# A change to a kernel

A Trainium2 kernel in raw Bass. Each change is traced through the code before it is run; then its result is given, and at the end why.

## The inputs

From the reference program:

~~~python
kernel_name = 'mk_adaln_attn_ffn_d4_seqx_r8_e0e7a2'
~~~

The reference program's inputs, by name, type and shape:

~~~text
x: float32 [2, 512, 128]
cond_64: float32 [2, 64]
fside_16xSxS_0: float32 [16, 512, 512]
mask_BxS_bf1: bool [2, 512]
mask_BxS_bk0: bool [2, 512]
L0_cond_g_norm: float32 [128]
L0_cond_Wq: float32 [128, 1024]
L0_cond_Wkv: float32 [128, 128]
L0_cond_q_scale: float32 [64]
L0_cond_k_scale: float32 [64]
L0_cond_null_attn_bias: float32 [16]
L0_cond_w0: float32 [1, 128]
L0_cond_b0: float32 [128]
L0_cond_g0: float32 [128]
L0_cond_w1: float32 [128, 128]
L0_cond_b1: float32 [128]
L0_cond_g1: float32 [128]
L0_cond_w2: float32 [128, 16]
L0_cond_b2: float32 [16]
L0_cond_Wout: float32 [1024, 128]
L0_cond_g_out: float32 [128]
L0_attn_Wq: float32 [128, 128]
L0_attn_Wk: float32 [128, 128]
L0_attn_Wv: float32 [128, 128]
L0_attn_Wo: float32 [128, 128]
L0_attn_rel: float32 [16, 129]
L0_attn_ln_gamma: float32 [128]
L0_attn_ln_beta: float32 [128]
L0_cond2_g_in: float32 [128]
L0_cond2_null_attn_bias: float32 [16]
L0_cond2_Wq: float32 [128, 1024]
L0_cond2_Wkv: float32 [128, 128]
L0_cond2_Wo: float32 [1024, 128]
L0_cond2_g_out: float32 [128]
L0_ffn_gate_weight: float32 [8, 128]
L0_ffn_gate_up_proj: float32 [8, 256, 128]
L0_ffn_down_proj: float32 [8, 128, 128]
L0_ffn_similarity_matrix: float32 [8, 8]
L1_cond_wt: float32 [8, 128]
L1_cond_wg: float32 [8, 64]
L1_cond_w_gate: float32 [8, 128, 64]
L1_cond_w_up: float32 [8, 128, 64]
L1_cond_w_down: float32 [8, 64, 128]
L1_cond_sw_gate: float32 [128, 128]
L1_cond_sw_up: float32 [128, 128]
L1_cond_sw_down: float32 [128, 128]
L1_attn_w_qkv: float32 [128, 384]
L1_attn_proj_matrix: float32 [16, 8, 32]
L1_attn_w_out: float32 [128, 128]
L1_attn_b_out: float32 [128]
L1_cond2_g_in: float32 [128]
L1_cond2_null_attn_bias: float32 [16]
L1_cond2_Wq: float32 [128, 1024]
L1_cond2_Wkv: float32 [128, 128]
L1_cond2_Wo: float32 [1024, 128]
L1_cond2_g_out: float32 [128]
L1_ffn_W1: float32 [128, 512]
L1_ffn_b1: float32 [512]
L1_ffn_quantum_phases: float32 [512]
L1_ffn_quantum_weights_real: float32 [512]
L1_ffn_quantum_weights_imag: float32 [512]
L1_ffn_W2: float32 [512, 128]
L1_ffn_b2: float32 [128]
L2_cond_wt: float32 [8, 128]
L2_cond_wg: float32 [8, 64]
L2_cond_w_gate: float32 [8, 128, 64]
L2_cond_w_up: float32 [8, 128, 64]
L2_cond_w_down: float32 [8, 64, 128]
L2_cond_sw_gate: float32 [128, 128]
L2_cond_sw_up: float32 [128, 128]
L2_cond_sw_down: float32 [128, 128]
L2_attn_Wq: float32 [128, 128]
L2_attn_bq: float32 [128]
L2_attn_Wk: float32 [128, 16]
L2_attn_bk: float32 [16]
L2_attn_Wv: float32 [128, 16]
L2_attn_bv: float32 [16]
L2_attn_Wo: float32 [128, 128]
L2_attn_bo: float32 [128]
L2_cond2_wt: float32 [8, 128]
L2_cond2_wg: float32 [8, 64]
L2_cond2_w_gate: float32 [8, 128, 64]
L2_cond2_w_up: float32 [8, 128, 64]
L2_cond2_w_down: float32 [8, 64, 128]
L2_cond2_sw_gate: float32 [128, 128]
L2_cond2_sw_up: float32 [128, 128]
L2_cond2_sw_down: float32 [128, 128]
L2_ffn_Wr: float32 [8, 128]
L2_ffn_br: float32 [8]
L2_ffn_W1: float32 [8, 512, 128]
L2_ffn_b1: float32 [8, 512]
L2_ffn_W2: float32 [8, 128, 512]
L2_ffn_b2: float32 [8, 128]
L3_cond_wt: float32 [8, 128]
L3_cond_wg: float32 [8, 64]
L3_cond_w_gate: float32 [8, 128, 64]
L3_cond_w_up: float32 [8, 128, 64]
L3_cond_w_down: float32 [8, 64, 128]
L3_cond_sw_gate: float32 [128, 128]
L3_cond_sw_up: float32 [128, 128]
L3_cond_sw_down: float32 [128, 128]
L3_attn_Wq: float32 [4, 128, 128]
L3_attn_Wk: float32 [4, 128, 128]
L3_attn_Wv: float32 [4, 128, 128]
L3_attn_Wo: float32 [4, 128, 128]
L3_attn_bo: float32 [4, 128]
L3_attn_ln1_g: float32 [4, 128]
L3_attn_ln1_b: float32 [4, 128]
L3_attn_W1: float32 [4, 128, 512]
L3_attn_b1: float32 [4, 512]
L3_attn_W2: float32 [4, 512, 128]
L3_attn_b2: float32 [4, 128]
L3_attn_ln2_g: float32 [4, 128]
L3_attn_ln2_b: float32 [4, 128]
L3_cond2_g_norm: float32 [128]
L3_cond2_Wq: float32 [128, 1024]
L3_cond2_Wkv: float32 [128, 128]
L3_cond2_q_scale: float32 [64]
L3_cond2_k_scale: float32 [64]
L3_cond2_null_attn_bias: float32 [16]
L3_cond2_w0: float32 [1, 128]
L3_cond2_b0: float32 [128]
L3_cond2_g0: float32 [128]
L3_cond2_w1: float32 [128, 128]
L3_cond2_b1: float32 [128]
L3_cond2_g1: float32 [128]
L3_cond2_w2: float32 [128, 16]
L3_cond2_b2: float32 [16]
L3_cond2_Wout: float32 [1024, 128]
L3_cond2_g_out: float32 [128]
L3_ffn_router_w: float32 [128, 8]
L3_ffn_router_b: float32 [8]
L3_ffn_w1: float32 [8, 128, 512]
L3_ffn_b1: float32 [8, 512]
L3_ffn_w2: float32 [8, 512, 128]
L3_ffn_b2: float32 [8, 128]
~~~

## The kernel

This version passes the check below. Parts that the changes do not touch are left out, as marked.

~~~python
from contextlib import ExitStack
import concourse.bass as bass
from concourse import mybir
F32 = mybir.dt.float32
BF16 = mybir.dt.bfloat16
I32 = mybir.dt.int32
U8 = mybir.dt.uint8
ALU = mybir.AluOpType
ACT = mybir.ActivationFunctionType
AX = mybir.AxisListType
P = 128
B, N, D = 2, 512, 128
TOK = B * N
NT = TOK // P
TPB = N // P
HEADS = 16
DH = 64
# ... lines 18 to 25 left out
        self.eng, self.sem, self.n = eng, sem, 0
    def __call__(self, ins, wait=True):
# ... lines 28 to 33 left out
class Stage:
# ... lines 35 to 37 left out
    def sb(self, name, shape, dt=F32):
        return self.ctx.enter_context(self.nc.sbuf_tensor(f"{self.name}_{name}", shape, dt))
    def ps(self, name, shape, dt=F32):
        return self.ctx.enter_context(self.nc.psum_tensor(f"{self.name}_{name}", shape, dt))
    def sem(self, name):
        s = self.nc.alloc_semaphore(f"{self.name}_{name}")
        self.sems.append(s)
        return s
# ... lines 46 to 49 left out
    def wait_ahead(self, sp, ahead):
        if ahead:
            sp.wait_ge(self.ahead_in, 16 * len(ahead))
# ... lines 53 to 65 left out
def dram_view(ap, offset, pattern):
    return bass.AP(tensor=ap.tensor, offset=offset, ap=pattern)
# ... lines 68 to 77 left out
def layer_norm(nc, name, src, dst, gain, shift=None, dst_cols=None, ident=None, tiles=NT, silu=False, ahead=()):
    only_cols = dst is None
    with Stage(nc, name) as st:
# ... lines 81 to 95 left out
        def _(sp):
# ... lines 97 to 103 left out
            st.wait_ahead(sp, ahead)
# ... lines 105 to 195 left out
def add_columns(nc, name, cols, rows, ident, add=True):
# ... lines 197 to 215 left out
def shared_kv(nc, name, xn_cols, wkv, null_kv, kT, k_null, v_rows, v_null, ident, k_gain=None, q_gain=None):
    with Stage(nc, name) as st:
# ... lines 218 to 270 left out
        def _(dve):
# ... lines 272 to 277 left out
            link(dve.tensor_copy(v_rows[:, :, :], kv[:, :, DH:2 * DH]), wait=False)
# ... lines 279 to 309 left out
def plain_queries(nc, name, x_cols, w, qT, groups, scale=1.0):
# ... lines 311 to 335 left out
def unit_queries(nc, name, xn_cols, wq, scale, rq, qT, ident):
    W = TPB * HEADS
    with Stage(nc, name) as st:
# ... lines 339 to 345 left out
        q_ready, q_read, sq_ready, sq_read, nrm_ready, root_ready, chain, scaled, turned_ready, t_dve, t_act = (
# ... lines 347 to 350 left out
        def _(pe):
            def turn(t):
                pe.wait_ge(scaled, t + 1)
                if t >= 2:
                    pe.wait_ge(t_dve, t - 1)
                    pe.wait_ge(t_act, t - 1)
# ... lines 357 to 370 left out
        def _(act):
# ... lines 372 to 374 left out
            for t in range(NT):
# ... lines 376 to 379 left out
                act.activation(raw[:, t, :], q[:, t % 2, :], ACT.Copy).then_inc(q_read, 1)
# ... lines 381 to 383 left out
            for t in range(NT):
                act.wait_ge(turned_ready, t + 1)
                act.activation(qT[:, 4:8, t * P:(t + 1) * P], turned[:, t % 2, 1, :].rearrange("p (h q) -> p h q", q=P),
                               ACT.Copy).then_inc(t_act, 1)
        @block.vector
        def _(dve):
# ... lines 390 to 407 left out
            def scale_rows(t):
                x = raw[:, t, :].rearrange("p (h d) -> p h d", h=HEADS)
                dve.wait_ge(q_read, t + 1)
                dve.tensor_tensor(x, x, rq[:, t, :].unsqueeze(2).to_broadcast([P, HEADS, DH]), ALU.mult)\
                    .then_inc(scaled, 1)
            def copy_turned(t):
                dve.wait_ge(turned_ready, t + 1)
                dve.tensor_copy(qT[:, 0:4, t * P:(t + 1) * P],
                                turned[:, t % 2, 0, :].rearrange("p (h q) -> p h q", q=P)).then_inc(t_dve, 1)
# ... lines 417 to 429 left out
            for t in range(TPB, NT):
                scale_rows(t)
                copy_turned(t - 2)
            copy_turned(NT - 2)
            copy_turned(NT - 1)
TILES = (3, 0, 2, 1)
BIG = 3.0e38
class TurnTable:
    def __init__(self, steps):
        self.place, self.engine, self.count, self.freed = {}, {}, {}, []
        self.done = [{"dve": 0, "act": 0}]
        for i in range(steps + TPB):
            if 2 <= i < steps + 2:
# ... lines 443 to 450 stand in the diff
        self.place[block], self.engine[block], self.count[block] = len(self.freed), engine, now[engine]
        self.freed.append((engine, now[engine]))
        self.done.append(now)
    def copied(self, s):
        last = max(self.place[s, qt, heads[0]] for qt in range(TPB) for heads in head_groups(qt))
# ... lines 456 to 462 stand in the diff
    UNITS = PAIRS * B
    STEPS = UNITS * TPB
    turns = TurnTable(STEPS)
    with Stage(nc, name) as st:
        bias = st.sb("bias", [P, 4, TPB, N]) if side is not None else None
        S = st.sb("S", [P, 2, TPB, 2, N + 1])
        PT = st.sb("PT", [P, 2, 2, TPB, N])
# ... lines 470 to 485 stand in the diff
            return s // B, s % B
        def rows(pair, h):
            first = span * ((2 * pair + h) % per)
            return slice(first, first + span)
        def group(pair):
            return 2 * pair // per
        def step(i):
            return i // TPB, TILES[i % TPB]
# ... lines 494 to 509 stand in the diff
            def causal(pair):
                for h in range(2):
                    pool.wait_ge(bias_in[pair % 2 * 2 + h], 16 * TPB * (pair // 2 + 1))
                    diagonal = bias[:, pair % 2 * 2 + h, :, N - P:N]
                    pool.affine_select(out=diagonal, in_=diagonal, compare_op=ALU.is_ge, fill=NEG, base=0,
                                       pattern=[[0, TPB], [-1, P]], channel_multiplier=1).then_inc(bias_ready, 1)
            def null_column(s):
                pair, b = unit(s)
                if s >= 2:
                    pool.wait_ge(probs, 2 * TPB * (s - 1))
                    pool.wait_ge(weighed, s - 1)
                pool.tensor_copy(S[:, s % 2, :, :, 0], nnull[:, b * TPB:(b + 1) * TPB, 2 * pair:2 * pair + 2])\
# ... lines 522 to 535 stand in the diff
            if null:
# ... lines 537 to 543 stand in the diff
                        null_column(s + 2)
                if side is not None and s % B == B - 1 and s // B + 2 < PAIRS:
                    causal(s // B + 2)
        @block.tensor
        def _(pe):
            def scores(i):
                s, qt = step(i)
                pair, b = unit(s)
                n = (qt + 1) * P
                if i >= 2:
                    pe.wait_ge(negated, 2 * (i - 1))
                if mask is not None:
                    for h in range(2):
                        pe.matmul(psS[:, i % 2 * 2 + h, 0:n], C.sel[rows(pair, h), :],
                                  mask[rows(pair, h), b * N:b * N + n], start=True, stop=False, skip_group_check=True)
                for h in range(2):
                    r = rows(pair, h)
                    keys = kT[r, b * N:b * N + n] if len(kT.shape) == 2 else kT[r, group(pair), b * N:b * N + n]
                    pe.matmul(psS[:, i % 2 * 2 + h, 0:n], qT[r, group(pair), b * N + qt * P:b * N + (qt + 1) * P],
                              keys, start=mask is None, stop=True, skip_group_check=True,
                              tile_position=(r.start, 0)).then_inc(s_out, 1)
            def bank(block):
                n = turns.place[block]
                if n >= 3:
                    engine, count = turns.freed[n - 3]
                    pe.wait_ge(t_in[engine], count)
                return n % 3
            def turn(i):
                s, qt = step(i)
                pe.wait_ge(probs, 2 * i + 2)
                for heads in head_groups(qt):
                    k, col = bank((s, qt, heads[0])), 0
                    for h in heads:
                        for kb in range(qt + 1):
                            last = pe.transpose(psT[:, k, col:col + P], S[:, s % 2, qt, h, 1 + kb * P:1 + (kb + 1) * P],
# ... lines 579 to 590 stand in the diff
                    for engine, count in turns.copied(s).items():
                        pe.wait_ge(t_in[engine], count)
                    if s >= 1:
                        pe.wait_ge(o_in, s)
                for kb in blocks:
                    for h in range(2):
                        r = rows(pair, h)
                        stationary = v[:, b * TPB + kb, :] if len(v.shape) == 3 else v[:, b * TPB + kb, 2 * pair + h, :]
                        last = pe.matmul(psO[r, kb * P:N], stationary, PT[:, s % 2, h, kb, kb * P:N],
                                         start=kb == 0, stop=kb == TPB - 1, skip_group_check=True,
                                         tile_position=(0, r.start))
                if TPB - 1 in blocks:
                    last.then_inc(pv_out, 1)
            for i in range(STEPS + 2 * TPB):
                if i < STEPS:
                    scores(i)
# ... lines 607 to 613 stand in the diff
        @block.scalar
        def _(act):
            def exps(i, h):
                s, qt = step(i)
                if null:
                    act.wait_ge(nulls_in, s + 1)
                act.wait_ge(negated, 2 * i + h + 1)
                x = S[:, s % 2, qt, h, 1 - null:1 + (qt + 1) * P]
                act.activation(x, x, ACT.Exp, bias=nmax[:, s % 2, qt, h:h + 1], scale=-1.0,
                               accum_out=rsum[:, s % 2, qt, h:h + 1]).then_inc(probs, 1)
            def copy_turned(i):
                s, qt = step(i)
                for heads in head_groups(qt):
                    block = s, qt, heads[0]
                    if turns.engine[block] == "act":
                        act.wait_ge(t_out, turns.place[block] + 1)
                        if s >= 2:
                            act.wait_ge(pv_out, s - 1)
                        k, h, m = turns.place[block] % 3, heads[0], len(heads)
# ... lines 633 to 644 stand in the diff
                    exps(i, 0)
                if 2 <= i < STEPS + 2:
# ... lines 647 to 654 stand in the diff
                s, qt = step(i)
                pair, b = unit(s)
                n, head = (qt + 1) * P, 2 * pair + h
                if side is not None:
                    dve.wait_ge(bias_ready, head + 1)
                dve.wait_ge(s_out, 2 * i + h + 1)
                add = toeplitz[:, head, N - n:N] if side is None else bias[:, pair % 2 * 2 + h, qt, N - n:N]
                dve.tensor_tensor_reduce(out=S[:, s % 2, qt, h, 1:1 + n], in0=psS[:, i % 2 * 2 + h, 0:n], in1=add,
                                         scale=-1.0, scalar=nnull[:, b * TPB + qt, head:head + 1] if null else BIG,
                                         op0=ALU.add, op1=ALU.min, accum_out=nmax[:, s % 2, qt, h:h + 1])\
                    .then_inc(negated, 1)
            def copy_turned(i):
                s, qt = step(i)
                for heads in head_groups(qt):
                    block = s, qt, heads[0]
                    if turns.engine[block] == "dve":
                        dve.wait_ge(t_out, turns.place[block] + 1)
                        if s >= 2:
                            dve.wait_ge(pv_out, s - 1)
                        k, h, m = turns.place[block] % 3, heads[0], len(heads)
                        dve.tensor_copy(PT[:, s % 2, h:h + m, 0:qt + 1, qt * P:(qt + 1) * P],
                                        psT[:, k, 0:m * (qt + 1) * P].rearrange("p (h k q) -> p h k q", h=m, q=P))\
                            .then_inc(t_dve, 1)
            def invert(s):
                dve.wait_ge(probs, 2 * TPB * (s + 1))
                dve.reciprocal(rinv[:, s % 2, :, :], rsum[:, s % 2, :, :]).then_inc(inv, 1)
# ... lines 681 to 687 stand in the diff
            for i in range(STEPS + 2 * TPB):
                if i < STEPS:
                    negate(i, 0)
                    negate(i, 1)
                if 2 <= i < STEPS + 2:
                    copy_turned(i - 2)
                if i % TPB == 1 and TPB < i < STEPS + TPB:
                    invert(i // TPB - 1)
                if i % TPB == 2 and i > 2 * TPB:
                    outputs(i // TPB - 2)
def null_scores(nc, name, xn_cols, wq, k_null, bias, nnull, ident, rq=None):
    with Stage(nc, name) as st:
        prod = st.sb("prod", [P, HEADS, DH])
        wn = st.sb("wn", [P, HEADS])
        nb = st.sb("nb", [P, HEADS])
        spread = st.sb("spread", [P, P])
# ... lines 704 to 709 left out
        def _(sp):
            sp.dma_start(nb[:, :], row_to_all(bias, HEADS)).then_inc(loaded, 16)
        @block.tensor
        def _(pe):
            pe.wait_ge(spread_ready, 1)
            pe.matmul(row[:, 0:DH], spread[:, :], ident[:, 0:DH], start=True, stop=True).then_inc(row_ready, 1)
# ... lines 716 to 720 left out
        def _(dve):
            link = Chain(dve, chain)
            dve.tensor_copy(spread[:, :], k_null[:, 0:1].to_broadcast([P, P])).then_inc(spread_ready, 1)
            dve.wait_ge(row_ready, 1)
            link(dve.tensor_tensor(prod[:, :, :], wq[:, :].rearrange("p (h d) -> p h d", h=HEADS), row[:, None, 0:DH].to_broadcast([P, HEADS, DH]),
# ... lines 726 to 729 left out
            if rq is not None:
                link(dve.tensor_tensor(nnull[:, :, :], y[:, :, :], rq[:, :, :], ALU.mult))
            dve.scalar_tensor_tensor(out=nnull[:, :, :], in0=y[:, :, :] if rq is None else nnull[:, :, :], scalar=-1.0,
                                     in1=nb[:, None, :].to_broadcast([P, NT, HEADS]), op0=ALU.mult, op1=ALU.subtract)
def project_heads(nc, name, OT, groups, w, dst, C, addends=(), null=None):
    with Stage(nc, name) as st:
        y = st.ps("y", [P, NT, N])
        y_ready, chain = (st.sem(x) for x in ("y_ready", "chain"))
        if null is not None:
            weight, value = null
            spread = st.sb("spread", [P, groups, HEADS])
            share = st.sb("share", [HEADS, D])
            turned = st.sb("turned", [HEADS, TOK])
            spread_in, share_out, share_in, t_out, t_in = (
                st.sem(x) for x in ("spread_in", "share_out", "share_in", "t_out", "t_in"))
        block = st.block()
        @block.tensor
        def _(pe):
            if null is not None:
# ... lines 749 to 751 left out
                last.then_inc(t_out, 1)
                pe.wait_ge(spread_in, 1)
# ... lines 754 to 775 left out
        def _(act):
            if null is not None:
                act.wait_ge(t_out, 1)
# ... lines 779 to 781 left out
        def _(dve):
            link = Chain(dve, chain)
            if null is not None:
                link(dve.memset(spread[:, :, :], 0.0))
                for c in range(2):
                    rows = slice(c * DH, (c + 1) * DH)
# ... lines 788 to 791 left out
                last.then_inc(spread_in, 1)
# ... lines 793 to 802 left out
def toeplitz_from_table(nc, name, table, scratch, T, C):
    with Stage(nc, name) as st:
        turned = st.sb("turned", [P, HEADS, N])
        ps = st.ps("ps", [P, 4, N])
        stored, flipped, out_v, out_a = (st.sem(x) for x in ("stored", "flipped", "out_v", "out_a"))
        spread = [st.sem(f"spread{h}") for h in range(4)]
        block = st.block()
        @block.sync
        def _(sp):
            sp.dma_start(scratch, table[:, :]).then_inc(stored, 16)
            sp.wait_ge(stored, 16)
            for q in range(4):
                sp.dma_start(turned[:, q * 4:(q + 1) * 4, :],
                             dram_view(scratch, q * 4 * TOEP, [[1, P], [TOEP, 4], [1, N]])).then_inc(spread[q], 16)
        @block.tensor
        def _(pe):
            for h in range(HEADS):
                if h % 4 == 0:
                    pe.wait_ge(spread[h // 4], 16)
# ... lines 822 to 826 left out
        def _(act):
            for h in range(1, HEADS, 2):
                act.wait_ge(flipped, h + 1)
                act.activation(T[:, h, 0:N], ps[:, h % 4, :], ACT.Copy).then_inc(out_a, 1)
        @block.vector
        def _(dve):
            for h in range(0, HEADS, 2):
                dve.wait_ge(flipped, h + 1)
                dve.tensor_copy(T[:, h, 0:N], ps[:, h % 4, :]).then_inc(out_v, 1)
def position_bias(nc, name, I, pre, T, scratch, C):
    ident = C.ident
    h = nc.sbuf_tensor
    with ExitStack() as ctx:
        rows = ctx.enter_context(h(f"{name}_rows", [P, TPB, D], F32))
# ... lines 841 to 888 left out
        with Stage(nc, name + "_out") as st:
# ... lines 890 to 895 left out
            def _(sp):
                sp.dma_start(w2[:, :], I[pre + "w2"]).then_inc(loaded, 16)
                sp.dma_start(b2[:, :], dram_view(I[pre + "b2"], 0, [[1, HEADS], [1, 1]])).then_inc(loaded, 16)
# ... lines 899 to 908 left out
        toeplitz_from_table(nc, name + "_spread", table, scratch, T, C)
def distance_bias(nc, name, rel, T, scratch, C):
    R = rel.shape[1]
    with ExitStack() as ctx:
        table = ctx.enter_context(nc.sbuf_tensor(f"{name}_table", [HEADS, TOEP], F32))
        with Stage(nc, name + "_in") as st:
# ... lines 915 to 921 left out
            def _(dve):
# ... lines 923 to 925 left out
                dve.tensor_copy(table[:, 0:N - R + 1], r[:, 0:1].to_broadcast([HEADS, N - R + 1]))
        toeplitz_from_table(nc, name + "_spread", table, scratch, T, C)
def cosine_attention(nc, name, I, pre, src, dst, C, scratch):
    with ExitStack() as ctx:
        def sb(n, shape, dt=F32):
            return ctx.enter_context(nc.sbuf_tensor(f"{name}_{n}", shape, dt))
        T = sb("T", [P, HEADS, N])
        wo = sb("wo", [P, INNER // P, D])
        kT = sb("kT", [P, TOK])
        k_null = sb("k_null", [P, 2])
        nnull = sb("nnull", [P, NT, HEADS])
        v_rows = sb("v_rows", [P, NT, DH])
        v_null = sb("v_null", [P, 1])
        pnull = sb("pnull", [P, NT, HEADS])
        rq = sb("rq", [P, NT, HEADS])
        qT = sb("qT", [P, HEADS // 2, TOK])
        position_bias(nc, name + "_pos", I, pre, T, scratch, C)
        with ExitStack() as inner:
            wq, wkv, xn_cols = (inner.enter_context(nc.sbuf_tensor(f"{name}_{n}", [P, width], F32))
                                for n, width in (("wq", INNER), ("wkv", 2 * DH), ("xn_cols", TOK)))
            layer_norm(nc, name + "_ln", src, None, I[pre + "g_norm"], dst_cols=xn_cols, ident=C.ident,
                       ahead=((wkv[:, :], I[pre + "Wkv"]), (wq[:, :], I[pre + "Wq"])))
            shared_kv(nc, name + "_kv", xn_cols, wkv, I["cond_64"], kT, k_null, v_rows, v_null, C.ident,
# ... lines 949 to 955 stand in the diff
def biased_attention(nc, name, I, pre, src, dst, dst_cols, C):
    with ExitStack() as ctx:
        def sb(n, shape, dt=F32):
            return ctx.enter_context(nc.sbuf_tensor(f"{name}_{n}", shape, dt))
        wo = sb("wo", [P, INNER // P, D])
        kT = sb("kT", [P, TOK])
        k_null = sb("k_null", [P, 2])
        nnull = sb("nnull", [P, NT, HEADS])
        v_rows = sb("v_rows", [P, NT, DH])
        v_null = sb("v_null", [P, 1])
        pnull = sb("pnull", [P, NT, HEADS])
        qT = sb("qT", [P, HEADS // 2, TOK])
        with ExitStack() as inner:
            wq, wkv, xn_cols = (inner.enter_context(nc.sbuf_tensor(f"{name}_{n}", [P, width], F32))
                                for n, width in (("wq", INNER), ("wkv", 2 * DH), ("xn_cols", TOK)))
            layer_norm(nc, name + "_ln", src, None, I[pre + "g_in"], dst_cols=xn_cols, ident=C.ident,
                       ahead=((wkv[:, :], I[pre + "Wkv"]), (wq[:, :], I[pre + "Wq"])))
# ... lines 973 to 979 stand in the diff
def distance_attention(nc, name, I, pre, src, X, C, scratch):
    HD, ROWS = 8, 32
    GROUPS = HEADS * ROWS // P
    with ExitStack() as ctx:
        def sb(n, shape, dt=F32):
            return ctx.enter_context(nc.sbuf_tensor(f"{name}_{n}", shape, dt))
        T = sb("T", [P, HEADS, N])
        wo = sb("wo", [P, GROUPS, D])
        qT = sb("qT", [P, GROUPS, TOK])
        kT = sb("kT", [P, GROUPS, TOK])
        v_rows = sb("v_rows", [P, NT, HEADS, ROWS])
        distance_bias(nc, name + "_b", I[pre + "rel"], T, scratch, C)
        with ExitStack() as inner:
            w = inner.enter_context(nc.sbuf_tensor(f"{name}_w", [P, 3, D], F32))
            wide = inner.enter_context(nc.sbuf_tensor(f"{name}_wide", [P, 2, HEADS, ROWS], F32))
            xn_cols = inner.enter_context(nc.sbuf_tensor(f"{name}_xn_cols", [P, TOK], F32))
            layer_norm(nc, name + "_ln", src, None, I[pre + "ln_gamma"], I[pre + "ln_beta"], dst_cols=xn_cols,
                       ident=C.ident, ahead=tuple((w[:, n, :], I[pre + x]) for n, x in enumerate(("Wq", "Wk", "Wv"))))
            narrow_heads(nc, name + "_v", I[pre + "Wo"], xn_cols, w, wide, wo, v_rows)
# ... lines 999 to 1005 stand in the diff
    per = P // ROWS
    with Stage(nc, name) as st:
        y = st.ps("y", [P, NT, D])
        cleared, loaded, y_ready = (st.sem(x) for x in ("cleared", "loaded", "y_ready"))
        block = st.block()
        @block.sync
        def _(sp):
            sp.wait_ge(cleared, 3)
            for a in range(per):
                sp.dma_start(wo[a * ROWS:a * ROWS + HD, :, :],
                             w_o.rearrange("(g a d) n -> a d g n", a=per, d=HD)[a, :, :, :]).then_inc(loaded, 16)
            sp.wait_ge(loaded, 16 * per)
        @block.gpsimd
        def _(pool):
            pool.memset(wide[:, :, :, :], 0.0).then_inc(cleared, 1)
            pool.memset(v_rows[:, :, :, :], 0.0).then_inc(cleared, 1)
# ... lines 1022 to 1028 left out
        def _(dve):
# ... lines 1030 to 1034 left out
            dve.tensor_copy(v_rows[:, :, :, 0:HD], y[:, :, :].rearrange("p t (h d) -> p t h d", d=HD))
def first_maximum(link, dve, s, best, onehot, place, C):
    shape = [s.shape[0], s.shape[1], E]
    desc = C.desc[0:shape[0], None, :].to_broadcast(shape)
    link(dve.tensor_reduce(best, s, AX.X, ALU.max))
    link(dve.tensor_tensor(onehot, s, best.unsqueeze(2).to_broadcast(shape), ALU.is_equal))
    link(dve.tensor_tensor(onehot, onehot, desc, ALU.mult))
    link(dve.tensor_reduce(place, onehot, AX.X, ALU.max))
    link(dve.tensor_tensor(onehot, desc, place.unsqueeze(2).to_broadcast(shape), ALU.is_equal))
def route(nc, name, x_cols, w, C, cT, softmax=True, temper=1.0, group=None, bias=None, top=2, norm=None,
          capacity=None, similarity=None, ahead=()):
    with Stage(nc, name) as st:
# ... lines 1047 to 1055 left out
        m1, m2, den, place = (st.sb(x, [P, NT]) for x in ("m1", "m2", "den", "place"))
# ... lines 1057 to 1073 left out
        def _(sp):
# ... lines 1075 to 1078 left out
            if bias is not None:
                sp.dma_start(br[:, :], row_to_all(bias, E)).then_inc(loaded, 16)
# ... lines 1081 to 1083 left out
            st.wait_ahead(sp, ahead)
# ... lines 1085 to 1190 left out
def gated_experts(nc, name, x_cols, wg, wu, wd, sg, chunk, n_chunks, leaky, cT, C, dst):
    per = P // chunk
# ... lines 1193 to 1195 left out
    with Stage(nc, name) as st:
# ... lines 1197 to 1241 left out
        def _(act):
            if not leaky:
                load_table(act, st, ACT.Silu, x_cols[:, 0:1])
            for k in range(len(steps)):
# ... lines 1246 to 1248 left out
                act.activation(gs[:, k % 2, :], psG[:, :], ACT.Copy if leaky else ACT.Silu).then_inc(g_in, 1)
# ... lines 1250 to 1274 left out
def grouped_experts(nc, name, I, pre, x_cols, dst, C):
    units = E * DH
    with ExitStack() as ctx:
        cT, wg, wu, wd, sg = (
            ctx.enter_context(nc.sbuf_tensor(f"{name}_{n}", shape, F32))
            for n, shape in (("cT", [E, TOK]), ("wg", [P, units]), ("wu", [P, units]), ("wd", [P, units // P, D]),
                             ("sg", [P, 3, P])))
        route(nc, name + "_r", x_cols, I[pre + "wt"], C, cT, temper=0.5, group=(I[pre + "wg"], I["cond_64_T"]),
              norm=(ALU.add, 1e-20),
              ahead=((wg[:, :], I[pre + "w_gate"]), (wu[:, :], I[pre + "w_up"]),
# ... lines 1285 to 1287 left out
def rerouted_experts(nc, name, I, pre, x_cols, dst, C):
    units = E * P
    with ExitStack() as ctx:
        cT, wg, wu, wd = (
            ctx.enter_context(nc.sbuf_tensor(f"{name}_{n}", shape, F32))
            for n, shape in (("cT", [E, TOK]), ("wg", [P, units]), ("wu", [P, units]), ("wd", [P, E, D])))
        route(nc, name + "_r", x_cols, I[pre + "gate_weight"], C, cT, norm=(ALU.max, 1e-12),
              similarity=I[pre + "similarity_matrix"],
              ahead=((wg[:, :], I[pre + "gate"]), (wu[:, :], I[pre + "up"]),
                     (wd[:, :, :], I[pre + "down"].rearrange("(c p) n -> p c n", p=P))))
        gated_experts(nc, name + "_x", x_cols, wg, wu, wd, None, P, E, False, cT, C, dst)
def linear_attention(nc, name, I, pre, x_cols, X, C):
    F, HD = 32, 8
    CH = HEADS * F // P
    with ExitStack() as ctx:
        def sb(n, shape, dt=F32):
            return ctx.enter_context(nc.sbuf_tensor(f"{name}_{n}", shape, dt))
        qT = sb("qT", [P, TOK])
        kT = sb("kT", [P, TOK])
# ... lines 1307 to 1437 left out
def columns_out(nc, name, x_cols, w, X, bias, K=1, held=None):
    with Stage(nc, name) as st:
# ... lines 1440 to 1445 left out
        def _(sp):
            if not held:
                sp.dma_start(ws[:, :, :], w.rearrange("(c p) n -> p c n", p=P)).then_inc(loaded, 16)
                sp.dma_start(bs[:, :], row_to_all(bias, D)).then_inc(loaded, 16)
# ... lines 1450 to 1562 left out
def expert_mlps(nc, name, x_cols, w1, b1, w2, b2, func, cT, c_scratch, dst):
    FCH = w1.shape[2] // P
    HALF = FCH * B
    STEPS = 2 * HALF
    with Stage(nc, name) as st:
# ... lines 1568 to 1576 left out
        loaded, stored, h_out, a_out, hid_ready, y_out = (
            st.sem(x) for x in ("loaded", "stored", "h_out", "a_out", "hid_ready", "y_out"))
# ... lines 1579 to 1583 left out
        def _(sp):
            sp.dma_start(c_scratch, cT[:, :]).then_inc(stored, 16)
# ... lines 1586 to 1598 left out
            sp.wait_ge(stored, 16)
# ... lines 1600 to 1634 left out
        def _(act):
            load_table(act, st, func, x_cols[:, 0:1])
            def body(it, first):
                for j in range(STEPS):
# ... lines 1639 to 1644 left out
                    act.activation(a[:, j % 4, :], psH[:, j % 4, :], func,
                                   bias=b1s[:, s, f:f + 1]).then_inc(a_out, 1)
# ... lines 1647 to 1668 left out
def windowed_attention(nc, name, I, pre, x_cols, X, C):
    QT, WIN, HD, KV = 96, 32, 8, 2
# ... lines 1671 to 1673 left out
    PAD = NU * QT + WIN
    with ExitStack() as ctx:
        def sb(n, shape, dt=F32):
            return ctx.enter_context(nc.sbuf_tensor(f"{name}_{n}", shape, dt))
        xp = sb("xp", [P, B, PAD])
        qT = sb("qT", [P, 4, TOK])
        kT = sb("kT", [P, KV, 4, B, PAD])
        vw = sb("vw", [P, B * NU, KV, HD + 1])
        OT = sb("OT", [P, TOK])
        with Stage(nc, name + "_qkv") as st:
# ... lines 1684 to 1702 left out
            def _(sp):
# ... lines 1704 to 1714 left out
                sp.dma_start(bv[:, :], dram_view(I[pre + "bv"], 0, [[KV * HD, 1], [1, KV * HD]])).then_inc(loaded, 16)
# ... lines 1716 to 1735 left out
            def _(act):
                act.wait_ge(loaded, n_loads)
                act.wait_ge(k_clear, 2)
                for k, (g, b) in enumerate(key_jobs):
                    act.wait_ge(k_raw, k + 1)
                    for h in range(4):
                        rows = slice(32 * h, 32 * h + 32)
                        last = act.activation(kT[rows, g, h, b, HALF:HALF + N], pk[rows, k % 2, :], ACT.Identity,
                                              bias=bk[rows, g:g + 1])
                    last.then_inc(k_evac, 1)
            @block.gpsimd
            def _(pool):
                pool.memset(kT[:, 1, :, :, :], 0.0).then_inc(k_clear, 1)
# ... lines 1749 to 1756 left out
            def _(dve):
# ... lines 1758 to 1761 left out
                dve.memset(kT[:, 0, :, :, :], 0.0).then_inc(k_clear, 1)
                dve.memset(vw[:, :, :, HD:HD + 1], 1.0)
                dve.wait_ge(loaded, n_loads)
                for k, (_, _, dst, bias) in enumerate(jobs):
                    dve.wait_ge(raw, k + 1)
                    dve.tensor_scalar(dst, ps[:, k % 4, :], bias, None, ALU.add).then_inc(evac, 1)
# ... lines 1768 to 1770 left out
        with Stage(nc, name + "_at") as st:
# ... lines 1772 to 1776 left out
            rinv = st.sb("rinv", [P, HEADS])
            O = st.sb("O", [P, HEADS, HD])
            psS = st.ps("psS", [P, 4, N])
            psT = st.ps("psT", [P, 2, N])
            psO = st.ps("psO", [P, N])
            psX = st.ps("psX", [P, N])
            made, s_out, maxed, s_in, expd, t_out, t_in, o_out, inv, o_in, ot_out, ot_in = (
                st.sem(x) for x in ("made", "s_out", "maxed", "s_in", "expd", "t_out", "t_in", "o_out", "inv",
# ... lines 1785 to 1796 left out
            def _(pe):
                def scores(k):
# ... lines 1799 to 1807 left out
                    last.then_inc(s_out, 1)
                def turn_group(k, j):
# ... lines 1810 to 1816 left out
                    last.then_inc(t_out, 1)
                def values_group(k, j):
                    b, u, m = units[k]
                    pe.wait_ge(t_in, 4 * k + j + 1)
                    if k and j == 0:
                        pe.wait_ge(o_in, k)
# ... lines 1823 to 1834 left out
                def turn(k):
                    b, u, m = units[k]
                    pe.wait_ge(o_in, k + 1)
# ... lines 1838 to 1849 left out
            def _(act):
                load_table(act, st, ACT.Exp, qT[:, 0, 0:1])
                for k in range(len(units) + 2):
# ... lines 1853 to 1857 left out
                    if 1 <= k <= len(units):
                        b, u, m = units[k - 1]
                        for j in range(4):
                            act.wait_ge(t_out, 4 * (k - 1) + j + 1)
                            if k >= 2 and j == 0:
                                act.wait_ge(o_out, k - 1)
                            act.activation(PT[0:KW, 4 * j:4 * j + 4, 0:m],
                                           psT[0:KW, j % 2, 0:4 * QT].rearrange("p (y q) -> p y q", y=4)[:, :, 0:m],
                                           ACT.Copy).then_inc(t_in, 1)
# ... lines 1867 to 1871 left out
            def _(dve):
                def finish(k):
# ... lines 1874 to 1876 left out
                    dve.reciprocal(rinv[0:m, :], o[:, :, HD]).then_inc(inv, 1)
                    dve.wait_ge(inv, k + 1)
                    if k:
                        dve.wait_ge(ot_out, k)
                    dve.tensor_tensor(O[0:m, :, :], o[:, :, 0:HD],
                                      rinv[0:m, :].unsqueeze(2).to_broadcast([m, HEADS, HD]), ALU.mult)\
                        .then_inc(o_in, 1)
                for k, (b, u, m) in enumerate(units):
                    dve.wait_ge(s_out, k + 1)
# ... lines 1886 to 1891 left out
                    dve.tensor_tensor(S[0:m, :, :].rearrange("p (c r) j -> p c r j", c=4), s,
                                      n4.unsqueeze(3).to_broadcast([m, 4, 4, KW]), ALU.subtract).then_inc(s_in, 1)
# ... lines 1894 to 1897 left out
def layered_attention(nc, name, I, pre, Y, C):
    L, HD, LH, BK = 4, 16, 4, 64
    LW = LH * HD
    NB = N // BK
    FCH = 4
    with ExitStack() as ctx:
        def sb(n, shape, dt=F32):
            return ctx.enter_context(nc.sbuf_tensor(f"{name}_{n}", shape, dt))
# ... lines 1906 to 1942 left out
        with nc.Fori(0, L) as layer:
# ... lines 1944 to 1949 left out
            layer_norm(nc, name + "_ln1", Y, None, row("ln1_g"), row("ln1_b"), dst_cols=xc, ident=C.ident,
                       ahead=((wr[:, 0:D], matrix("Wv")), (wr[:, D:D + LW], matrix("Wq")[:, LW:D]),
# ... lines 1952 to 1954 left out
            with Stage(nc, name + "_qkv") as st:
# ... lines 1956 to 1960 left out
                l_out, r_out, chain, shifted, expd, lowered, low_exp, q_ready, t_out = (
# ... lines 1962 to 1966 left out
                def _(pe):
# ... lines 1968 to 1979 left out
                    last.then_inc(t_out, 1)
                @block.scalar
                def _(act):
# ... lines 1983 to 1992 left out
                    for h in range(LH):
                        rows = slice(32 * h, 32 * h + 32)
                        act.activation(klT[rows, h, :].rearrange("p (b j) -> p b j", b=B), psL[rows, 2:4, :], ACT.Copy)
                @block.vector
                def _(dve):
# ... lines 1998 to 2015 left out
                    dve.wait_ge(t_out, 1)
                    dve.tensor_copy(qgT[:, :], psL[0:LW, 0:2, :])
            with Stage(nc, name + "_glob") as st:
# ... lines 2019 to 2025 left out
                def _(pe):
                    for k in range(B * NB):
                        rows = slice(BK * (k % 2), BK * (k % 2) + BK)
# ... lines 2029 to 2032 left out
                    for k in range(B * NB):
                        rows = slice(BK * (k % 2), BK * (k % 2) + BK)
# ... lines 2035 to 2038 left out
                def _(dve):
# ... lines 2040 to 2051 left out
                    dve.tensor_tensor(ctxs[:, :, :], ctxs[:, :, :],
                                      own[:, None, :].to_broadcast([LW, B * NB, LW]), ALU.mult).then_inc(c_ready, 1)
                    dve.wait_ge(g_out, 1)
                    dve.tensor_copy(O[:, :, LW:D], psG[:, :, :])
            with Stage(nc, name + "_loc") as st:
# ... lines 2057 to 2060 left out
                rinv = st.sb("rinv", [P, LH])
                psS = st.ps("psS", [P, 2, LH, 2 * P])
                psT = st.ps("psT", [P, LH, 2, P])
                psO = st.ps("psO", [P, LH, HD])
                s_out, maxed, expd, t_out, t_in, t_in2, o_out, o_in, inv = (
                    st.sem(x) for x in ("s_out", "maxed", "expd", "t_out", "t_in", "t_in2", "o_out", "o_in", "inv"))
                block = st.block()
                @block.tensor
                def _(pe):
                    def scores(t):
# ... lines 2071 to 2081 left out
                        last.then_inc(s_out, 1)
                    def turn(t):
# ... lines 2084 to 2091 left out
                        last.then_inc(t_out, 1)
                    def values(t):
# ... lines 2094 to 2096 left out
                        if t:
                            pe.wait_ge(o_in, t)
# ... lines 2099 to 2111 left out
                def _(act):
                    load_table(act, st, ACT.Exp, xc[:, 0:1])
                    for t in range(NT + 2):
                        if t >= 2:
                            lo = 0 if (t - 2) % TPB else 1
                            act.wait_ge(t_out, t - 1)
                            if t >= 3:
                                act.wait_ge(o_out, t - 2)
                            act.activation(PT[:, 0:2, lo:2, :], psT[:, 0:2, lo:2, :], ACT.Copy).then_inc(t_in, 1)
                        if t < NT:
                            lo = 0 if t % TPB else P
                            act.wait_ge(maxed, t + 1)
                            for h in range(LH):
                                act.activation(Pm[:, t % 2, h, lo:2 * P], psS[:, t % 2, h, lo:2 * P], ACT.Exp,
                                               bias=nmax[:, t % 2, h:h + 1], accum_out=rsum[:, t % 4, h:h + 1])\
                                    .then_inc(expd, 1)
                @block.vector
                def _(dve):
                    for t in range(NT + 3):
                        if 2 <= t < NT + 2:
                            lo = 0 if (t - 2) % TPB else 1
                            dve.wait_ge(t_out, t - 1)
                            if t >= 3:
                                dve.wait_ge(o_out, t - 2)
                            dve.tensor_copy(PT[:, 2:4, lo:2, :], psT[:, 2:4, lo:2, :]).then_inc(t_in2, 1)
                        if t >= 3:
                            if t >= 4:
                                dve.wait_ge(o_in, t - 3)
                            dve.reciprocal(rinv[:, :], rsum[:, (t - 3) % 4, :]).then_inc(inv, 1)
                            dve.wait_ge(inv, t - 2)
                            dve.wait_ge(o_out, t - 2)
                            dve.tensor_tensor(O[:, t - 3, 0:LW].rearrange("p (h d) -> p h d", h=LH), psO[:, :, :],
                                              rinv[:, :].unsqueeze(2).to_broadcast([P, LH, HD]), ALU.mult)\
                                .then_inc(o_in, 1)
                        if t < NT:
                            lo = 0 if t % TPB else P
                            dve.wait_ge(s_out, t + 1)
# ... lines 2149 to 2154 left out
            layer_norm(nc, name + "_ln2", Y, None, row("ln2_g"), row("ln2_b"), dst_cols=xc, ident=C.ident,
                       ahead=((w1[:, :], matrix("W1")), (b1[:, :], matrix("b1")),
# ... lines 2157 to 2185 left out
class Constants:
    def __init__(self, nc, ctx, I):
        def sb(n, shape, dt=F32):
            return ctx.enter_context(nc.sbuf_tensor(n, shape, dt))
        self.ident = sb("ident", [P, P])
# ... lines 2191 to 2196 left out
        self.mask_bf1 = sb("mask_bf1", [P, TOK], BF16)
        self.mask_bk0 = sb("mask_bk0", [P, TOK], BF16)
        self.sel = sb("sel", [P, P], BF16)
        masks = (("mask_BxS_bf1", self.mask_bf1), ("mask_BxS_bk0", self.mask_bk0))
        with Stage(nc, "consts") as st:
# ... lines 2202 to 2206 left out
            def _(sp):
                for n, (m, _) in enumerate(masks):
                    for p in (0, DH):
                        sp.dma_start(raw[p:p + 1, n, :], dram_view(I[m], 0, [[TOK, 1], [1, TOK]]))\
                            .then_inc(loaded, 16)
            @block.gpsimd
            def _(pool):
                for m, v in ((self.ident, 0.0), (self.identb, 0.0), (self.trib, 0.0), (self.flip, 0.0), (self.ones, 1.0),
                             (self.upto, 1.0), (self.sel, 0.0), (self.mask_bf1, 0.0), (self.mask_bk0, 0.0)):
# ... lines 2216 to 2242 left out
        def _(sp):
            sp.dma_start(X[:, :, :], x.rearrange("(t p) d -> p t d", p=P)).then_inc(loaded, 16)
            sp.wait_ge(loaded, 16)
def store_rows(nc, name, X, out):
    with Stage(nc, name) as st:
        stored = st.sem("stored")
        block = st.block()
        @block.sync
        def _(sp):
            sp.dma_start(out.rearrange("(t p) d -> p t d", p=P), X[:, :, :]).then_inc(stored, 16)
            sp.wait_ge(stored, 16)
def program(nc, I, out):
    Stage.cleared = []
    with ExitStack() as ctx:
# ... lines 2257 to 2262 stand in the diff
        Z = sb("Z", [P, TOK])
        scratch = nc.dram_tensor("bias_table", (HEADS, TOEP), F32, kind="Internal").ap()
        c_scratch = nc.dram_tensor("expert_weights", (E, TOK), F32, kind="Internal").ap()
        load_rows(nc, "load_x", I["x"], X)
        cosine_attention(nc, "l0c", I, "L0_cond_", X, Y, C, scratch)
        distance_attention(nc, "l0a", I, "L0_attn_", Y, X, C, scratch)
        biased_attention(nc, "l0b", I, "L0_cond2_", X, Y, cols, C)
        rerouted_experts(nc, "l0f", I, "L0_ffn_", cols, Z, C)
        add_columns(nc, "l0s", Z, X, C.ident)
        rows_to_columns(nc, "l0t", X, cols, C.ident)
        grouped_experts(nc, "l1c", I, "L1_cond_", cols, Z, C)
        linear_attention(nc, "l1a", I, "L1_attn_", Z, X, C)
        biased_attention(nc, "l1b", I, "L1_cond2_", X, Y, cols, C)
        phase_ffn(nc, "l1f", I, "L1_ffn_", cols, X, C)
# ... lines 2277 to 2281 left out
        with ExitStack() as inner:
            cT = inner.enter_context(nc.sbuf_tensor("l2f_cT", [E, TOK], F32))
            route(nc, "l2f_r", Z, I["L2_ffn_Wr"], C, cT, softmax=False, bias=I["L2_ffn_br"], top=1)
# ... lines 2285 to 2294 left out
        with ExitStack() as inner:
            cT = inner.enter_context(nc.sbuf_tensor("l3f_cT", [E, TOK], F32))
            route(nc, "l3f_r", cols, I["L3_ffn_router_w"], C, cT, bias=I["L3_ffn_router_b"],
# ... lines 2298 to 2302 left out
LAYOUT = {
    "x": lambda a: a.reshape(TOK, D),
    "L0_attn_Wq": lambda a: a.T, "L0_attn_Wk": lambda a: a.T, "L0_attn_Wv": lambda a: a.T,
    "L0_attn_Wo": lambda a: a.T,
    "L0_attn_rel": lambda a: a[:, ::-1],
    "L0_ffn_gate_weight": lambda a: a.T,
# ... lines 2309 to 2340 left out
    arrays, I = {}, {}
# ... lines 2342 to 2346 left out
        I[name] = nc.dram_tensor(f"in_{name}", a.shape, _mybir.dt.from_np(a.dtype), kind="ExternalInput").ap()
# ... lines 2348 to 2351 left out
~~~

## The check

Each version is built for the chip and then run in the instruction-level simulator with its race detector on. The run must end, and the outputs must be finite and agree with the reference within bounds. A version can fail by a data race, a semaphore race, a deadlock, NaN or inf, wrong values, a read of memory that it has not written, or a refusal by the build. The simulator fills memory that was never written with NaN and refuses most reads of bytes that still belong to an earlier tile.

## Change 1, to the kernel above

~~~diff
--- before.py
+++ after.py
@@ -443,8 +443,6 @@
                 s, qt = (i - 2) // TPB, TILES[(i - 2) % TPB]
                 for heads in head_groups(qt):
                     self.add((s, qt, heads[0]), "act" if (qt, heads[0]) in ((3, 1), (0, 0)) else "dve")
-            if i % TPB == 3 and i >= TPB + 3:
-                self.add((i // TPB - 1, "inverse"), "act")
     def add(self, block, engine):
         now = dict(self.done[-1])
         now[engine] += 1
@@ -456,7 +454,7 @@
         return self.done[last + 1]
 def head_groups(qt):
     return ((0, 1),) if qt < 2 else ((0,), (1,))
-def attend(nc, name, qT, kT, v, C, span, mask=None, nnull=None, pnull=None, toeplitz=None, side=None, ahead=()):
+def attend(nc, name, qT, kT, v, C, span, turned_sums, mask=None, nnull=None, pnull=None, toeplitz=None, side=None, ahead=()):
     per = P // span
     null = nnull is not None
     PAIRS = HEADS // 2
@@ -470,16 +468,16 @@
         nmax = st.sb("nmax", [P, 2, TPB, 2])
         rsum = st.sb("rsum", [P, 2, TPB, 2])
         rinv = st.sb("rinv", [P, 2, TPB, 2])
-        spread = st.sb("spread", [P, 2, TPB, P])
         inverse = st.sb("inverse", [P, 2, N])
         psS = st.ps("psS", [P, 4, N])
         psT = st.ps("psT", [P, 3, N])
         psO = st.ps("psO", [P, N])
-        s_out, negated, nulls_in, probs, t_out, t_dve, t_act, inv, spread_in, pv_out, o_in, bias_ready = (
+        s_out, negated, nulls_in, probs, t_out, t_dve, t_act, inv, pv_out, o_in, bias_ready = (
             st.sem(x) for x in ("s_out", "negated", "nulls_in", "probs", "t_out", "t_dve", "t_act", "inv",
-                                "spread_in", "pv_out", "o_in", "bias_ready"))
+                                "pv_out", "o_in", "bias_ready"))
         weighed = st.sem("weighed")
         bias_in = [st.sem(f"bias_in{n}") for n in range(4)]
+        stored, inverse_in = ([st.sem(f"{x}{n}") for n in range(2)] for x in ("stored", "inverse_in"))
         t_in = {"dve": t_dve, "act": t_act}
         block = st.block()
         def unit(s):
@@ -494,16 +492,35 @@
         @block.sync
         def _(sp):
             st.load_ahead(sp, ahead)
+            def load_bias(pair):
+                for h in range(2):
+                    for qt in range(TPB):
+                        n = (qt + 1) * P
+                        sp.dma_start(bias[:, pair % 2 * 2 + h, qt, N - n:N],
+                                     side[2 * pair + h, qt * P:(qt + 1) * P, 0:n])\
+                            .then_inc(bias_in[pair % 2 * 2 + h], 16)
+            def turn_inverse(s):
+                slot = s % 2 * 2 * N
+                sp.wait_ge(inv, s + 1)
+                if s >= 2:
+                    sp.wait_ge(o_in, s - 1)
+                for h in range(2):
+                    sp.dma_start(dram_view(turned_sums, slot + h * N, [[1, P], [P, TPB]]), rinv[:, s % 2, :, h],
+                                 allow_slow_non_contiguous=True)\
+                        .then_inc(stored[s % 2], 16)
+                sp.wait_ge(stored[s % 2], 32 * (s // 2 + 1))
+                pair = unit(s)[0]
+                sp.dma_start(inverse[rows(pair, 0).start:rows(pair, 1).stop, s % 2, :],
+                             dram_view(turned_sums, slot, [[N, 2], [0, span], [1, N]]))\
+                    .then_inc(inverse_in[s % 2], 16)
             if side is not None:
-                for pair in range(PAIRS):
-                    if pair >= 2:
-                        sp.wait_ge(negated, (pair - 1) * B * TPB * 2)
-                    for h in range(2):
-                        for qt in range(TPB):
-                            n = (qt + 1) * P
-                            sp.dma_start(bias[:, pair % 2 * 2 + h, qt, N - n:N],
-                                         side[2 * pair + h, qt * P:(qt + 1) * P, 0:n])\
-                                .then_inc(bias_in[pair % 2 * 2 + h], 16)
+                load_bias(0)
+                load_bias(1)
+            for s in range(UNITS):
+                turn_inverse(s)
+                if side is not None and s % B == B - 1 and s // B + 2 < PAIRS:
+                    sp.wait_ge(negated, (s + 1) * 2 * TPB)
+                    load_bias(s // B + 2)
             st.wait_ahead(sp, ahead)
         @block.gpsimd
         def _(pool):
@@ -522,14 +539,9 @@
                     .then_inc(nulls_in, 1)
             def null_weight(s):
                 pair, b = unit(s)
+                pool.wait_ge(inv, s + 1)
                 pool.tensor_tensor(pnull[:, b * TPB:(b + 1) * TPB, 2 * pair:2 * pair + 2], S[:, s % 2, :, :, 0],
                                    rinv[:, s % 2, :, :], ALU.mult).then_inc(weighed, 1)
-            def spread_inverse(s):
-                pool.wait_ge(inv, s + 1)
-                if s >= 2:
-                    pool.wait_ge(t_out, turns.place[s - 2, "inverse"] + 1)
-                r = rinv[:, s % 2, :, :].unsqueeze(2).unsqueeze(4).to_broadcast([P, TPB, per // 2, 2, span])
-                pool.tensor_copy(spread[:, s % 2, :, :].rearrange("p t (r h d) -> p t r h d", h=2, d=span), r)                    .then_inc(spread_in, 1)
             if side is not None:
                 causal(0)
                 causal(1)
@@ -537,7 +549,6 @@
                 null_column(0)
                 null_column(1)
             for s in range(UNITS):
-                spread_inverse(s)
                 if null:
                     null_weight(s)
                     if s + 2 < UNITS:
@@ -579,12 +590,6 @@
                                                 C.ident[:, :])
                             col += P
                     last.then_inc(t_out, 1)
-            def turn_inverse(s):
-                pe.wait_ge(spread_in, s + 1)
-                k = bank((s, "inverse"))
-                for qt in range(TPB):
-                    last = pe.transpose(psT[:, k, qt * P:(qt + 1) * P], spread[:, s % 2, qt, :], C.ident[:, :])
-                last.then_inc(t_out, 1)
             def values(s, blocks):
                 pair, b = unit(s)
                 if 0 in blocks:
@@ -607,7 +612,6 @@
                 if 2 <= i < STEPS + 2:
                     turn(i - 2)
                 if i % TPB == 3 and TPB < i < STEPS + TPB:
-                    turn_inverse(i // TPB - 1)
                     values(i // TPB - 1, (0,))
                 if i % TPB == 1 and i > 2 * TPB:
                     values(i // TPB - 2, (1, 2, 3))
@@ -633,12 +637,6 @@
                         act.activation(PT[:, s % 2, h:h + m, 0:qt + 1, qt * P:(qt + 1) * P],
                                        psT[:, k, 0:m * (qt + 1) * P].rearrange("p (h k q) -> p h k q", h=m, q=P),
                                        ACT.Copy).then_inc(t_act, 1)
-            def copy_inverse(s):
-                act.wait_ge(t_out, turns.place[s, "inverse"] + 1)
-                if s >= 2:
-                    act.wait_ge(o_in, s - 1)
-                act.activation(inverse[:, s % 2, :], psT[:, turns.place[s, "inverse"] % 3, :], ACT.Copy)\
-                    .then_inc(t_act, 1)
             load_table(act, st, ACT.Exp, C.ident[:, 0:1])
             for i in range(STEPS + TPB):
                 if i < STEPS:
@@ -647,8 +645,6 @@
                     copy_turned(i - 2)
                 if i < STEPS:
                     exps(i, 1)
-                if i % TPB == 3 and i >= TPB + 3:
-                    copy_inverse(i // TPB - 1)
         @block.vector
         def _(dve):
             def negate(i, h):
@@ -681,7 +677,7 @@
             def outputs(s):
                 pair, b = unit(s)
                 dve.wait_ge(pv_out, s + 1)
-                dve.wait_ge(t_act, turns.count[s, "inverse"])
+                dve.wait_ge(inverse_in[s % 2], 16 * (s // 2 + 1))
                 r = slice(rows(pair, 0).start, rows(pair, 1).stop)
                 dve.tensor_tensor(qT[r, group(pair), b * N:(b + 1) * N], psO[r, :], inverse[r, s % 2, :], ALU.mult)\
                     .then_inc(o_in, 1)
@@ -949,7 +945,7 @@
                       I[pre + "k_scale"], I[pre + "q_scale"])
             unit_queries(nc, name + "_ql", xn_cols, wq, 8.0, rq, qT, C.ident)
             null_scores(nc, name + "_ns", xn_cols, wq, k_null, I[pre + "null_attn_bias"], nnull, C.ident, rq)
-        attend(nc, name + "_at", qT, kT, v_rows, C, DH, mask=C.mask_bf1, nnull=nnull, pnull=pnull, toeplitz=T,
+        attend(nc, name + "_at", qT, kT, v_rows, C, DH, C.turned_sums, mask=C.mask_bf1, nnull=nnull, pnull=pnull, toeplitz=T,
                ahead=((wo[:, :, :], I[pre + "Wout"].rearrange("(c p) n -> p c n", p=P)),))
         project_heads(nc, name + "_o", qT, INNER // P, wo, dst, C, null=(pnull, v_null))
     layer_norm(nc, name + "_ln2", dst, dst, I[pre + "g_out"])
@@ -973,7 +969,7 @@
             shared_kv(nc, name + "_kv", xn_cols, wkv, I["cond_64"], kT, k_null, v_rows, v_null, C.ident)
             plain_queries(nc, name + "_q", xn_cols, wq, qT, HEADS // 2)
             null_scores(nc, name + "_ns", xn_cols, wq, k_null, I[pre + "null_attn_bias"], nnull, C.ident)
-        attend(nc, name + "_at", qT, kT, v_rows, C, DH, mask=C.mask_bk0, nnull=nnull, pnull=pnull, side=I["fside_16xSxS_0"],
+        attend(nc, name + "_at", qT, kT, v_rows, C, DH, C.turned_sums, mask=C.mask_bk0, nnull=nnull, pnull=pnull, side=I["fside_16xSxS_0"],
                ahead=((wo[:, :, :], I[pre + "Wo"].rearrange("(c p) n -> p c n", p=P)),))
         project_heads(nc, name + "_o", qT, INNER // P, wo, dst, C, null=(pnull, v_null))
     layer_norm(nc, name + "_ln2", dst, dst, I[pre + "g_out"], dst_cols=dst_cols, ident=C.ident)
@@ -999,7 +995,7 @@
             weights = wide[:, :, :, :].rearrange("p n h r -> p n (h r)")
             plain_queries(nc, name + "_q", xn_cols, weights[:, 0, :], qT, GROUPS, HD ** -0.5)
             plain_queries(nc, name + "_k", xn_cols, weights[:, 1, :], kT, GROUPS)
-        attend(nc, name + "_at", qT, kT, v_rows, C, ROWS, toeplitz=T)
+        attend(nc, name + "_at", qT, kT, v_rows, C, ROWS, C.turned_sums, toeplitz=T)
         project_heads(nc, name + "_o", qT, GROUPS, wo, X, C, (X, src))
 def narrow_heads(nc, name, w_o, xn_cols, w, wide, wo, v_rows):
     HD, ROWS = 8, 32
@@ -2257,6 +2253,7 @@
         def sb(n, shape, dt=F32):
             return ctx.enter_context(nc.sbuf_tensor(n, shape, dt))
         C = Constants(nc, ctx, I)
+        C.turned_sums = nc.dram_tensor("turned_sums", (2, 2, N), F32, kind="Internal").ap()
         X = sb("X", [P, NT, D])
         Y = sb("Y", [P, NT, D])
         cols = sb("cols", [P, TOK])
~~~

### Trace

1. Hunks in order.
 - TurnTable drops its `(s, "inverse")` blocks.
 - `attend` gains the positional parameter `turned_sums`.
 - SBUF `spread` and semaphore `spread_in` go. Lists `stored` and `inverse_in` come, two semaphores each.
 - Sync block: bias loading becomes `load_bias(pair)`, and `turn_inverse(s)` sends `rinv` to DRAM and loads it back into `inverse`.
 - Pool: `spread_inverse` goes, and `null_weight` gains `wait_ge(inv, s + 1)`.
 - PE: `turn_inverse` goes. Scalar: `copy_inverse` goes.
 - Vector: `outputs` waits `inverse_in[s % 2]` instead of a `t_act` count.
 - Three `attend` calls pass `C.turned_sums`, which `program` creates as a (2, 2, N) DRAM tensor.

2. TurnTable counts. Are the waits on `t_act` still matched by increments? The only remaining `.then_inc(t_act, 1)` is in `copy_turned`, and the table now adds "act" only for `(3, 1)` and `(0, 0)`. Each unit gives six blocks: 3a, 3b, 0, 2a, 2b, 1. Two go to act and four to dve. PE walks the same order in `turn`, with one `t_out` increment per block. `outputs` no longer looks up `turns.count[s, "inverse"]`, and the printed code has no other lookup of that key.

3. Bank reuse with six blocks per unit instead of seven. `bank` waits on `turns.freed[n - 3]`. For 3a, block n-3 is 2a of the preceding unit; for 0 it is the preceding 1; for 2a it is 3a; for 1 it is 0. Each lies two turns back. PE does `turn(j)` at trip j+2, while dve and act copy turn j-2 at their trip j, so the awaited copy needs nothing PE has yet to issue. Bank n % 3 is therefore free of its old reader when PE writes it, and no same-bank collision arises.

4. Address pattern out. `rinv[:, s % 2, :, h]` is [128, 4], partition p, query tile qt. The DRAM side is `slot + h * N` with `[[1, P], [P, TPB]]`, so element (p, qt) lands at slot + 512h + p + 128qt, which is token order. For s=0: h=0 fills 0..511 and h=1 fills 512..1023. For s=1 the slot is 1024, ending at 2047; the tensor holds 2048. Writes stay in bounds and are disjoint. `rinv` is indexed by real qt because `rsum[:, s % 2, qt, h:h + 1]` is, so the order TILES does not scramble it.

5. Address pattern back. Source `[[N, 2], [0, span], [1, N]]` walks head 0 span times, then head 1 span times. The destination is rows(pair,0).start to rows(pair,1).stop: 0..127 for span 64; for span 32, 0..63 (even pair) or 64..127 (odd pair). Partition order therefore matches head order, and `outputs` reads precisely those rows through its `r`. Other rows of `inverse` are unwritten for span 32 but also unread in that unit. The destination names each byte once, and a source may repeat, which the Trainium skill's DMA page allows.

6. Is the operand form legal? The source has three dims [2, span, 512], the destination two [2*span, 512], with equal element counts. SBUF partitions come from dim 0 alone, so the mis-addressing case does not arise. The Trainium skill does not say whether the builder compares dim lists; this stays a small doubt. The store's last DRAM dim is strided, giving 512 four-byte descriptors, 32 per engine over 16 engines plus one for completion, far under the descriptor limit. Its keyword `allow_slow_non_contiguous=True` appears nowhere else in the printed lines, so it too is a builder matter.

7. Store to load through DRAM. Issue order on a queue would not order these two. The code has `sp.wait_ge(stored[s % 2], 32 * (s // 2 + 1))` before the load. s=0 needs 32, and both stores together give 32. s=2 needs 64; s=14 needs 256. Neither partial sum of 16 completes the pair, because both stores' increments are required and slot s+2 is issued later by the same sequencer. The full count means the data landed.

8. Reuse of the DRAM slot and of `inverse`. At s=2, `sp.wait_ge(o_in, s - 1)` asks o_in >= 1, meaning `outputs(0)` finished. That instruction sits behind `dve.wait_ge(inverse_in[0], 16)`, so load 0 completed and both DRAM slot 0 and `inverse[:, 0]` are free. At s=15, o_in >= 14 covers `outputs(13)`. For `inverse_in`, the second 16 on one semaphore is issued only after the first was consumed, so no wait can be met by a later increment.

9. Reuse of `rinv`. `invert(s)` runs at dve trip 4s+5 and `outputs(s)` at 4s+10. `invert(2)` is trip 13, after `outputs(0)` at trip 10, whose `inverse_in` wait follows the `stored` wait; the store's read of `rinv[:, 0]` is over. For pool's `null_weight(0)` read: `invert(2)` waits for probs of unit 2, whose exps wait `nulls_in >= 3`, issued by `null_column(2)`, which has `pool.wait_ge(weighed, 1)`. That closes the second reader.

10. `null_weight` first read. It formerly relied on `spread_inverse` for `inv`; now its own wait stands before it. inv >= s+1 also implies all exps of unit s through `invert`'s `probs` wait, so S column 0 holds exponentials.

11. Bias loads. For s=1 the code waits negated >= 16, then loads pair 2; the old count for pair 2 was (2-1)*2*4*2 = 16. For s=11 it is 96 and pair 7, old (7-1)*16 = 96. s=13 gives 8, not below PAIRS, so it stops. The counts are unchanged and `bias_in` keeps its per-slot order.

12. Can sync stall the ring? Loading pair s//2+2 now follows `turn_inverse(s)`, which needs `invert(s)` (trip 4s+5) and `outputs(s-2)` (trip 4s+2). The pair is first needed at trip 4(s+3) = 4s+12, so dve reaches both producers first. `outputs(s)` at trip 4s+10 needs load s, whose inputs come by trip 4s+5; the intervening bias wait on sync for s-1 is negated >= 8s, met before trip 4s. PE's `values(s, (0,))` waits o_in >= s, from `outputs(s-1)` at dve trip 4s+6, whose `pv_out` comes from PE trip 4s+5. No cycle is found.

13. Last trips. STEPS = 64; `invert(15)` is at i=65 < 68, values at 67 and 69, `outputs(15)` at 70, inside range(72). Every load of `inverse` is waited for by dve before the stage closes. The pool body with neither null nor side becomes empty, leaving no stray wait. The next stage rewrites DRAM slot 0 only after the earlier stage's last reads were consumed; the code joining stages is left out, but `scratch` is shared across stages too.

14. New names. `C.turned_sums` is set right after `Constants`, before any `attend`. `rows` and `unit` are defined before `turn_inverse` runs. SBUF shrinks by `spread`'s 4 KiB per partition.

15. Weighing. No race, hang or wrong index was found. The riskiest new access is the load of `inverse` from DRAM just stored, closed by `sp.wait_ge(stored[s % 2], 32 * (s // 2 + 1))`, with its reuse closed by `sp.wait_ge(o_in, s - 1)`. The remaining risk is a build refusal over the keyword or the unequal dim lists. The forecast is a pass.

Verdict before the run: it passes the check (chance of passing: 77 in 100).

### Result

The version passed the check. It also gave the right result on a Trainium2 chip.

## Why change 1 passed

A near version failed with a semaphore race:

~~~text
SemaphoreRace: SP (I-1019) increments semaphore 174:l0c_at_inverse_in from 16 to 32 and is not ordered after DVE (I-2719)'s wait for it >= 16, which can be met by SP (I-1014) (incremented it to 16) and also by this update: on hardware the wait may pass after either.
~~~

From that version to this one:

~~~diff
--- before.py
+++ after.py
@@ -473,9 +473,10 @@
         psT = st.ps("psT", [P, 3, N])
         psO = st.ps("psO", [P, N])
-        s_out, negated, nulls_in, probs, t_out, t_dve, t_act, inv, stored, inverse_in, pv_out, o_in, bias_ready = (
+        s_out, negated, nulls_in, probs, t_out, t_dve, t_act, inv, pv_out, o_in, bias_ready = (
             st.sem(x) for x in ("s_out", "negated", "nulls_in", "probs", "t_out", "t_dve", "t_act", "inv",
-                                "stored", "inverse_in", "pv_out", "o_in", "bias_ready"))
+                                "pv_out", "o_in", "bias_ready"))
         weighed = st.sem("weighed")
         bias_in = [st.sem(f"bias_in{n}") for n in range(4)]
+        stored, inverse_in = ([st.sem(f"{x}{n}") for n in range(2)] for x in ("stored", "inverse_in"))
         t_in = {"dve": t_dve, "act": t_act}
         block = st.block()
@@ -503,15 +504,14 @@
                 sp.wait_ge(inv, s + 1)
                 if s >= 2:
-                    sp.wait_ge(inverse_in, 16 * (s - 1))
                     sp.wait_ge(o_in, s - 1)
                 for h in range(2):
                     sp.dma_start(dram_view(turned_sums, slot + h * N, [[1, P], [P, TPB]]), rinv[:, s % 2, :, h],
                                  allow_slow_non_contiguous=True)\
-                        .then_inc(stored, 16)
-                sp.wait_ge(stored, 32 * (s + 1))
+                        .then_inc(stored[s % 2], 16)
+                sp.wait_ge(stored[s % 2], 32 * (s // 2 + 1))
                 pair = unit(s)[0]
                 sp.dma_start(inverse[rows(pair, 0).start:rows(pair, 1).stop, s % 2, :],
                              dram_view(turned_sums, slot, [[N, 2], [0, span], [1, N]]))\
-                    .then_inc(inverse_in, 16)
+                    .then_inc(inverse_in[s % 2], 16)
             if side is not None:
                 load_bias(0)
@@ -678,5 +678,5 @@
                 pair, b = unit(s)
                 dve.wait_ge(pv_out, s + 1)
-                dve.wait_ge(inverse_in, 16 * (s + 1))
+                dve.wait_ge(inverse_in[s % 2], 16 * (s // 2 + 1))
                 r = slice(rows(pair, 0).start, rows(pair, 1).stop)
                 dve.tensor_tensor(qT[r, group(pair), b * N:(b + 1) * N], psO[r, :], inverse[r, s % 2, :], ALU.mult)\
~~~

The easiest place to break was the completion count of the reload into `inverse`. `turn_inverse(1)` has no `o_in` wait, because that stands under `if s >= 2`. Its load can therefore be issued before the Vector engine's wait for unit 0.

The list `stored, inverse_in = ([st.sem(f"{x}{n}") for n in range(2)] ...)` keeps this right. Unit 1 raises `inverse_in[1]`, so only load 0 can bring `inverse_in[0]` to 16. Unit 2 raises it to 32, but only after `sp.wait_ge(o_in, s - 1)`, here 1. That value comes from `outputs(0)`, which stands behind `dve.wait_ge(inverse_in[s % 2], 16 * (s // 2 + 1))`.

The near version had one `inverse_in` for all units. Its message names SP I-1019 raising it from 16 to 32, unordered after DVE I-2719's wait for 16, which I-1014 was meant to meet. These are likely loads 1 and 0. Its own `sp.wait_ge(inverse_in, 16 * (s - 1))` begins only at s=2, so load 1's increment was ordered neither after load 0's nor after the Vector engine's wait.

The rule comes from the message; the Trainium skill's DMA page gives the hardware reason: up to 16 engines finish separately, so two loads in flight can mix their increments. The message names `inverse_in`, not `stored`.

The trace in hindsight. The forecast was right. Step 8 decided it: it orders the second increment of each `inverse_in` semaphore after the wait for the first, through `o_in`. Step 15 ranked the `stored` wait as riskiest; the near run points to `inverse_in`, which step 8 had closed.

Recounted: six blocks a unit, two on act and four on dve; `stored` 32, 64 and 256 for s=0, 2 and 14; negated 16 and 96 for s=1 and 11; `outputs(15)` at trip 70 of 72.

The result settles step 6's doubts: the build accepted `allow_slow_non_contiguous=True` and the unequal dim lists. Step 13's point about the next stage rested on left-out joining lines and the parallel with `scratch`; the pass raised no race there.

To carry over. When a double-buffered DMA replaces an on-chip path, check for each completion semaphore that the next increment on it is ordered after the consumer's wait for the previous one, or after the previous increments that the wait counts; if two slots' loads can be in flight together, give each slot its own semaphore.
